# Semaphore accounting for the early half-load of the first stacked unit in the attention pipeline

A Trainium2 kernel in raw Bass, reviewed for correctness before it was run.

## The reference

~~~python
import numpy as np
import jax
import jax.numpy as jnp
def _softmax(x, axis=-1):
    return jax.nn.softmax(x, axis=axis)
def _gelu(x):
    return jax.nn.gelu(x, approximate=True)
def _silu(x):
    return jax.nn.silu(x)
def _sigmoid(x):
    return jax.nn.sigmoid(x)
def _layernorm(x, axis=-1, eps=1e-05):
    m = jnp.mean(x, axis=axis, keepdims=True)
    v = jnp.var(x, axis=axis, keepdims=True)
    return (x - m) / jnp.sqrt(v + eps)
def _scatter_add(tgt, idx, src, axis=0):
    return tgt.at[idx].add(src)
def _segment_sum(src, seg, n):
    return jax.ops.segment_sum(src, seg, n)
kernel_name = 'mk_prb_d1_jaxref_r8_5b882e'
def setup_inputs(seed: int=0):
    np.random.seed(seed)
    _w = jnp.asarray
    def _L0_attn_setup():
        import jax, jax.numpy as jnp
        import numpy as np
        EMBED_DIM = 128
        NUM_HEADS = 16
        HEAD_DIM = EMBED_DIM // NUM_HEADS
        WL_CHANNELS = 16
        BATCH = 1
        SEQ = 128
        KERR = 2.7e-18 * 1000000.0
        SCALE = 1.0 / np.sqrt(HEAD_DIM)
        W_INIT = 0.02
        key = jax.random.key(seed)
        ks = jax.random.split(key, 7)
        x = jax.random.normal(ks[0], (BATCH, SEQ, EMBED_DIM), dtype=jnp.float32)
        Wq = jax.random.normal(ks[1], (EMBED_DIM, EMBED_DIM), dtype=jnp.float32) * W_INIT
        Wk = jax.random.normal(ks[2], (EMBED_DIM, EMBED_DIM), dtype=jnp.float32) * W_INIT
        Wv = jax.random.normal(ks[3], (EMBED_DIM, EMBED_DIM), dtype=jnp.float32) * W_INIT
        Wo = jax.random.normal(ks[4], (EMBED_DIM, EMBED_DIM), dtype=jnp.float32) * W_INIT
        bq = jnp.zeros((EMBED_DIM,), jnp.float32)
        bk = jnp.zeros((EMBED_DIM,), jnp.float32)
        bv = jnp.zeros((EMBED_DIM,), jnp.float32)
        bo = jnp.zeros((EMBED_DIM,), jnp.float32)
        phase_modulators = jax.random.normal(ks[5], (WL_CHANNELS, NUM_HEADS), dtype=jnp.float32)
        interference_weights = jnp.ones((WL_CHANNELS,), jnp.float32)
        return {'x': x, 'Wq': Wq, 'bq': bq, 'Wk': Wk, 'bk': bk, 'Wv': Wv, 'bv': bv, 'Wo': Wo, 'bo': bo, 'phase_modulators': phase_modulators, 'interference_weights': interference_weights}
    _L0_attn_in = _L0_attn_setup()
    def _L0_ffn_setup():
        import jax, jax.numpy as jnp
        import numpy as np
        B, S, D = (4, 256, 128)
        E = 8
        DFF = 512
        CAP_FACTOR = 1.25
        key = jax.random.key(seed)
        ks = jax.random.split(key, 4)
        std_gate = float(np.sqrt(0.1 / D))
        inputs = jax.random.normal(ks[0], (B, S, D), dtype=jnp.float32)
        gate_w = jax.random.normal(ks[1], (E, D), dtype=jnp.float32) * std_gate
        w1 = jax.random.normal(ks[2], (E, D, DFF), dtype=jnp.float32) * (1.0 / np.sqrt(D))
        b1 = jnp.zeros((E, DFF), dtype=jnp.float32)
        w2 = jax.random.normal(ks[3], (E, DFF, D), dtype=jnp.float32) * (1.0 / np.sqrt(DFF))
        b2 = jnp.zeros((E, D), dtype=jnp.float32)
        return {'inputs': inputs, 'gate_w': gate_w, 'w1': w1, 'b1': b1, 'w2': w2, 'b2': b2}
    _L0_ffn_in = _L0_ffn_setup()
    _d = {'L0_attn_x': _L0_attn_in['x'], 'L0_attn_Wq': _L0_attn_in['Wq'], 'L0_attn_bq': _L0_attn_in['bq'], 'L0_attn_Wk': _L0_attn_in['Wk'], 'L0_attn_bk': _L0_attn_in['bk'], 'L0_attn_Wv': _L0_attn_in['Wv'], 'L0_attn_bv': _L0_attn_in['bv'], 'L0_attn_Wo': _L0_attn_in['Wo'], 'L0_attn_bo': _L0_attn_in['bo'], 'L0_attn_phase_modulators': _L0_attn_in['phase_modulators'], 'L0_attn_interference_weights': _L0_attn_in['interference_weights'], 'L0_ffn_gate_w': _L0_ffn_in['gate_w'], 'L0_ffn_w1': _L0_ffn_in['w1'], 'L0_ffn_b1': _L0_ffn_in['b1'], 'L0_ffn_w2': _L0_ffn_in['w2'], 'L0_ffn_b2': _L0_ffn_in['b2']}
    _x0 = _d['L0_attn_x']
    _d['L0_attn_x'] = jax.random.normal(jax.random.fold_in(jax.random.key(seed), 1), (16, 256, 128), dtype=_x0.dtype)
    del _x0
    return _d
def reference(L0_attn_x, L0_attn_Wq, L0_attn_bq, L0_attn_Wk, L0_attn_bk, L0_attn_Wv, L0_attn_bv, L0_attn_Wo, L0_attn_bo, L0_attn_phase_modulators, L0_attn_interference_weights, L0_ffn_gate_w, L0_ffn_w1, L0_ffn_b1, L0_ffn_w2, L0_ffn_b2):
    def _L0_attn_ref(x, Wq, bq, Wk, bk, Wv, bv, Wo, bo, phase_modulators, interference_weights):
        import jax, jax.numpy as jnp
        import numpy as np
        EMBED_DIM = 128
        NUM_HEADS = 16
        HEAD_DIM = EMBED_DIM // NUM_HEADS
        WL_CHANNELS = 16
        BATCH = 1
        SEQ = 128
        KERR = 2.7e-18 * 1000000.0
        SCALE = 1.0 / np.sqrt(HEAD_DIM)
        W_INIT = 0.02
        B, S, E = x.shape
        H, D = (NUM_HEADS, HEAD_DIM)
        def proj(W, b):
            y = jnp.einsum('bse,ef->bsf', x, W) + b
            return y.reshape(B, S, H, D).transpose(0, 2, 1, 3)
        Q = proj(Wq, bq)
        K = proj(Wk, bk)
        V = proj(Wv, bv)
        cos_pm = jnp.cos(phase_modulators)
        def wl_step(acc, wl):
            cpm, iw = wl
            m = cpm[None, :, None, None]
            Qw = Q * m
            Kw = K * m
            scores = jnp.einsum('bhqd,bhkd->bhqk', Qw, Kw) * SCALE
            scores = scores * jnp.cos(KERR * scores * scores)
            attn = jax.nn.softmax(scores, axis=-1)
            out = jnp.einsum('bhqk,bhkd->bhqd', attn, V)
            return (acc + out * iw, None)
        acc0 = jnp.zeros((B, H, S, D), x.dtype)
        acc, _ = jax.lax.scan(wl_step, acc0, (cos_pm, interference_weights))
        combined = acc / WL_CHANNELS
        combined = combined.transpose(0, 2, 1, 3).reshape(B, S, E)
        return jnp.einsum('bse,ef->bsf', combined, Wo) + bo
    def _L0_ffn_ref(inputs, gate_w, w1, b1, w2, b2):
        import jax, jax.numpy as jnp
        import numpy as np
        B, S, D = (4, 256, 128)
        E = 8
        DFF = 512
        CAP_FACTOR = 1.25
        d_model = inputs.shape[-1]
        tokens = inputs.reshape(-1, d_model)
        T = tokens.shape[0]
        num_experts = gate_w.shape[0]
        capacity = int(np.ceil(CAP_FACTOR * T / num_experts))
        logits = jnp.einsum('td,ed->te', tokens.astype(jnp.float32), gate_w)
        probs = jax.nn.softmax(logits, axis=-1)
        expert_idx = jnp.argmax(probs, axis=-1)
        mask = jax.nn.one_hot(expert_idx, num_experts, dtype=jnp.float32)
        ranks = jnp.cumsum(mask, axis=0) - 1.0
        keep = (ranks < capacity) * mask
        pos = ranks.astype(jnp.int32)
        sec_mask = jax.nn.one_hot(pos, capacity, dtype=jnp.float32) * keep[:, :, None]
        combine_weights = probs[:, :, None] * sec_mask
        dispatch = jnp.einsum('tec,td->ecd', sec_mask, tokens)
        h = jax.nn.relu(jnp.einsum('ecd,edh->ech', dispatch, w1) + b1[:, None, :])
        expert_out = jnp.einsum('ech,ehd->ecd', h, w2) + b2[:, None, :]
        ans = jnp.einsum('tec,ecd->td', combine_weights, expert_out)
        return ans.reshape(inputs.shape)
    x = L0_attn_x
    xn = _layernorm(x, axis=-1)
    x = x + _L0_attn_ref(xn, L0_attn_Wq, L0_attn_bq, L0_attn_Wk, L0_attn_bk, L0_attn_Wv, L0_attn_bv, L0_attn_Wo, L0_attn_bo, L0_attn_phase_modulators, L0_attn_interference_weights) + _L0_ffn_ref(xn, L0_ffn_gate_w, L0_ffn_w1, L0_ffn_b1, L0_ffn_w2, L0_ffn_b2)
    return x
_drawn_inputs = setup_inputs
def setup_inputs(seed=0):
    import zlib
    import numpy as np
    out = dict(_drawn_inputs(seed))
    spreads = {'L0_attn_bq': (0.0, 0.8),
     'L0_attn_bk': (0.0, 0.8),
     'L0_attn_bv': (0.0, 0.379),
     'L0_attn_bo': (0.0, 0.1),
     'L0_attn_interference_weights': (1.0, 0.6),
     'L0_ffn_b1': (0.0, 0.585),
     'L0_ffn_b2': (0.0, 0.416)}
    factors = {'L0_attn_Wq': 8.0,
     'L0_attn_Wk': 8.0,
     'L0_attn_Wv': 8.0,
     'L0_attn_Wo': 2.913,
     'L0_attn_phase_modulators': 8.0}
    for name, (base, spread) in spreads.items():
        noise = np.random.default_rng([zlib.crc32(name.encode()), seed]).standard_normal(out[name].shape)
        drawn = base * np.exp(spread * noise) if base else spread * noise
        out[name] = jnp.asarray(drawn.astype(out[name].dtype))
    for name, factor in factors.items():
        out[name] = (out[name] * factor).astype(out[name].dtype)
    return out
~~~

## The kernel before

This version failed with a semaphore race:

~~~text
SemaphoreRace: PE (I-1005) waits for semaphore $101 stack_in1 >= 64, which can be met by SP (I-113) (incremented it to 16), SP (I-114) (incremented it to 32), SP (I-115) (incremented it to 48), SP (I-116) (incremented it to 64) and also by SP (I-129) (incremented it to 80), SP (I-130) (incremented it to 96), SP (I-131) (incremented it to 112), SP (I-132) (incremented it to 128): on hardware the wait may pass after either.
~~~

Parts that the change does not touch are left out, as marked.

~~~python
import numpy as np
import concourse.bass as bass
from concourse import mybir
from contextlib import ExitStack
def attention_and_experts(nc, x, Wq, bq, Wk, bk, Wv, bv, Wo, bo, phase, weights, gate_w, w1, b1, w2, b2, out):
    f32, bf16, i32 = mybir.dt.float32, mybir.dt.bfloat16, mybir.dt.int32
    ALU, ACT, AX = mybir.AluOpType, mybir.ActivationFunctionType, mybir.AxisListType
    ds = bass.ds
    BATCH, SEQ, D = x.shape
    W, H = phase.shape
    HD = D // H
    E, _, DFF = w1.shape
    P = 128
    TOK = BATCH * SEQ
    TILES = TOK // P
    QT = SEQ // P
    SIDES = 2
    SIDE_B = BATCH // SIDES
    SIDE_TILES = TILES // SIDES
    SIDE_TOK = TOK // SIDES
    UNITS = SIDES * H
    BLK = QT * SEQ
    COLS = SIDE_B * BLK
    BANK = 512
    CAP = -(-5 * TOK // (4 * E))
    CT = CAP // P
    HC = CAP // 2
    FCH = DFF // P
    SCALE = 1.0 / np.sqrt(HD)
    KERR = 2.7e-18 * 1000000.0
    EPS = 1e-5
    PARTS = 3
    PROD = PARTS * PARTS * HD
    MAXROW = 96
    STACK = MAXROW + PARTS
    VC = 32
    OC = HD + 1
    SLOTS = VC // OC
    LEAD = (SLOTS - 1) * OC
    GR = 4
    OTW = (BANK // P) * GR
    TWO_PI = 2.0 * np.pi
# ... lines 43 to 45 left out
    ROUND = 1.5 * 2.0**23
    S_PLAIN = 0.9 * np.sqrt(2.0**-12 / KERR)
    parts_dram = nc.dram_tensor("qk_parts", (2, SIDES, D, PARTS, SIDE_TOK), bf16, kind="Internal").ap()
    slots_dram = nc.dram_tensor("dispatched", (E * CAP + TOK, D), f32, kind="Internal").ap()
    expert_dram = nc.dram_tensor("expert_out", (E * CAP, D), f32, kind="Internal").ap()
    TB = BANK // P
    NQ = TOK // BANK
    NQ_SIDE = NQ // SIDES
    CHUNKS = 4
    CH = TILES // CHUNKS
    WH = W // 2
    RING = 2
    FIRST_OF = (0, 3, 6, 8, 11, 14)
    LAST_OF = (2, 5, 7, 10, 13, 15)
    GROUPS = len(FIRST_OF)
    GROUP_OF = tuple(sum(w > last for last in LAST_OF) for w in range(W))
    DCOLS = 4 * SEQ
    ALL_CHUNKS = COLS // DCOLS
    DOPS = 7
    MANT = 2.0**23
    LOG2E = float(np.log2(np.e))
    FLOOR = -127.0 * MANT
    QUAD = (-2.20121121, 14.14633, 2.04406053, 2.66350)
    LN_FACTOR = float(np.log(2.0 * 73.88484))
    ZCOLS = 1024
    ctx = ExitStack()
    with ctx:
        def sb(name, shape, dt=f32):
            return ctx.enter_context(nc.sbuf_tensor(name, shape, dt))
        def sem(name):
            return ctx.enter_context(nc.semaphore(name))
# ... lines 77 to 97 left out
        T = [sb(f"T{i}", [P, COLS]) for i in range(2)]
        Pr = [sb(f"Pr{i}", [P, COLS]) for i in range(RING)]
        work = sb("work", [P, 2 * CAP + 4 * DFF])
        PARTW = PARTS * BANK // 2
# ... lines 102 to 113 left out
        idx_scatter, idx_gather = sb("idx_scatter", [P, TILES], i32), sb("idx_gather", [P, TILES], i32)
        Qs = [sb(f"Qs{i}", [P, SIDE_TOK], bf16) for i in range(2)]
        Ks = [sb(f"Ks{i}", [P, SIDE_TOK], bf16) for i in range(2)]
        Vst = [sb(f"Vst{i}", [P, LEAD + SIDE_TILES * VC]) for i in range(2)]
        Vst_blocks = [v[:, LEAD:LEAD + SIDE_TILES * VC].rearrange("p (t c) -> p t c", c=VC) for v in Vst]
# ... lines 119 to 135 left out
        banks = [ctx.enter_context(nc.psum_tensor(f"bank{i}", [P, BANK], f32)) for i in range(7)]
        bank_b = ctx.enter_context(nc.psum_tensor("bank_b", [P, 2 * BANK], bf16))
        pv_bank, tr_bank, sc_bank, x_bank = banks[0:2], banks[2], banks[3:5], banks[5:7]
        turned_max = tr_bank[:, 0:P // 2].bitcast(bf16)
        sum_bank = bank_b[:, BANK:BANK + 2 * OTW * HD].bitcast(f32)
        stack_in = [sem(f"stack_in{i}") for i in range(2)]
        LOADS = (1 + PARTS) * 16
        parts_out = [sem(f"parts_out{i}") for i in range(2)]
        small_in, const_ready = sem("small_in"), sem("const_ready")
        SMALL = 5 * 16
        def over(a, n):
            return a.unsqueeze(2).to_broadcast([P, a.shape[1], n])
        def load_stack(sp, u, par, c0=0, n=SIDE_TOK, done=None):
            rows = parts_dram[:, :, :, :, :].rearrange("k s f i c -> k (s f) i c")
            q, k = (rows[kind, ds(u * HD, HD), :, ds(c0, n)] for kind in range(2))
            (d_step, _), (i_step, _), (c_step, _) = k.ap
            to = slice(0, n) if done else slice(c0, c0 + n)
            sp.dma_start(Ks[par][0:PROD, to], bass.AP(k.tensor, k.offset, [[0, PARTS], [i_step, HD * PARTS], [c_step, n]])
                         ).then_inc(done or stack_in[par], 16)
            for i in range(PARTS):
                qi = q[:, i, :]
                sp.dma_start(Qs[par][i * PARTS * HD:(i + 1) * PARTS * HD, to],
                             bass.AP(qi.tensor, qi.offset, [[d_step, HD], [0, PARTS], [c_step, n]])).then_inc(done or stack_in[par], 16)
        def store_parts(sp, i):
            col = i // 2 * BANK
            sp.dma_start(parts_dram[i % 2, 1, :, :, col:col + BANK], part[i % 2]).then_inc(parts_out[i % 2], 16)
        def v_to_tiles(n, bank):
            side, ts = n // NQ_SIDE, (n % NQ_SIDE) * TB
            size = H * SIDE_TILES * HD
            dst = Vall[:, side * size:(side + 1) * size].rearrange("p (h t d) -> p t h d", h=H, d=HD)
            return nc.vector.tensor_tensor(dst[:, ts:ts + TB, :, :], bank[:, :].rearrange("p (t h d) -> p t h d", h=H, d=HD),
                                           bv_s[:, :].rearrange("p (h d) -> p h d", d=HD).unsqueeze(1).to_broadcast([P, TB, H, HD]), ALU.add)
        zeros = d_scaled
        K_HALF = SIDE_TOK
        Q0, K0 = T[1][:, 0:K_HALF], T[1][:, K_HALF:2 * K_HALF]
        HALF_B = SIDE_B // 2
        HALF_T = SIDE_TILES // 2
        RG = P // HALF_B
# ... lines 174 to 177 left out
        def scratch(n):
            cut[0] += n
            return shared[:, :, :].rearrange("p c k -> p (c k)")[:, cut[0] - n:cut[0]]
        phase_s = scratch(W * H)
        ph = scratch(4 * W * H).rearrange("p (a b) -> p a b", a=4)
        wsq = scratch(2 * D)
        w_first = scratch(P)
        b_first = scratch(1)
        norms, bias_abs, bound = scratch(2), scratch(2), scratch(4)
        one = scratch(4)[0:1, :]
        one_root = scratch(1)
        part_ring = part + [region[:, SIDE_TOK + i * PARTW:SIDE_TOK + (i + 1) * PARTW].bitcast(bf16).rearrange("p (i c) -> p i c", i=PARTS)
                            for i in range(2)]
        first_banks = (banks[2], banks[3], banks[4], bank_b[:, :].bitcast(f32))
        T0_LOW = (banks[5], banks[6], banks[0], banks[1])
        T0_HIGH = (banks[3], banks[4], bank_b[:, :].bitcast(f32), banks[2])
        x_in = [sem(f"x_in{c}") for c in range(SIDE_TILES // TB)]
        x1_in = [sem(f"x1_in{c}") for c in range(2)]
        wqk_in, bias_in, first_in, phase_in = sem("wqk_in"), sem("bias_in"), sem("first_in"), sem("phase_in")
        wv_in, row_weight_in, zeroed, pool_const = sem("wv_in"), sem("row_weight_in"), sem("zeroed"), sem("pool_const")
        root_table, weight_room = sem("root_table"), sem("weight_room")
        w_squared, norms_made, norms_ready, bound_ready, bound_turned = (sem(n) for n in (
            "w_squared", "norms_made", "norms_ready", "bound_ready", "bound_turned"))
        chain, pool_chain, var_ready, root_ready, rstd_ready = (sem(n) for n in (
            "chain", "pool_chain", "var_ready", "root_ready", "rstd_ready"))
        flag_ready, angle, sine, scales_ready = sem("flag_ready"), sem("angle"), sem("sine"), sem("scales_ready")
        xn_vector, xn_scalar, xT_made, xT_copied = sem("xn_vector"), sem("xn_scalar"), sem("xT_made"), sem("xT_copied")
        qk_made, q_copied, k_copied = sem("qk_made"), sem("q_copied"), sem("k_copied")
        first_made, first_read, nm_made, nm_spread, t0_made, t0_low, t0_high = (sem(n) for n in (
            "first_made", "first_read", "nm_made", "nm_spread", "t0_made", "t0_low", "t0_high"))
        part_out = [sem(f"part_out{i}") for i in range(4)]
        part_split, part_done = sem("part_split"), sem("part_done")
        x_made, x_read = sem("x_made"), sem("x_read")
        v_staged = sem("v_staged")
        PART0 = NQ_SIDE
        GB = PART0 + 2 * NQ_SIDE
        LOGITS0 = GB + 1
        SIDE1 = LOGITS0 + 1
        def pre_sync(sp):
            xv = x.rearrange("b (t p) d -> p (b t) d", p=P)
            for c in range(SIDE_TILES // TB):
                sp.dma_start(base[:, c * TB:(c + 1) * TB, :], xv[:, c * TB:(c + 1) * TB, :]).then_inc(x_in[c], 16)
            sp.dma_start(wv_s[:, :], Wv).then_inc(wv_in, 16)
            sp.dma_start(bv_s[:, :], bv.partition_broadcast(P)).then_inc(wv_in, 16)
            sp.wait_ge(const_ready, 1)
            rows = P * ZCOLS // D
            for z in range(E * CAP // rows):
                sp.dma_start(slots_dram[z * rows:(z + 1) * rows, :].rearrange("(p a) d -> p (a d)", p=P), zeros[:, :].bitcast(f32)).then_inc(zeroed, 16)
            sp.dma_start(gb_rows[:, 0, :], b1.rearrange("e (f p) -> (e f) p", p=P)).then_inc(small_in, 16)
            sp.dma_start(gb_rows[0:E, 1, :], gate_w).then_inc(small_in, 16)
            sp.dma_start(iw_s[:, :], weights.partition_broadcast(P)).then_inc(small_in, 16)
            sp.dma_start(bo_s[:, :], bo.partition_broadcast(P)).then_inc(small_in, 16)
            sp.dma_start(wo_s[:, :], Wo).then_inc(small_in, 16)
            sp.wait_ge(weight_room, 1)
            for w in range(W):
                q = GROUP_OF[w]
                row = (w - FIRST_OF[q]) * OC + HD
                sp.dma_start(row_weight[row:P:VC, q:q + 1], weights.rearrange("(a w) -> a w", a=1)[:, w:w + 1].to_broadcast([GR, 1])
                             ).then_inc(row_weight_in, 16)
            for c in range(2):
                s = slice(SIDE_TILES + c * CH, SIDE_TILES + (c + 1) * CH)
                sp.dma_start(base[:, s, :], xv[:, s, :]).then_inc(x1_in[c], 16)
        def pre_gpsimd(pool):
            pool.memset(one_col[:, :], 1.0).then_inc(root_table, 1)
            pool.memset(row_weight[:, :], float(W)).then_inc(weight_room, 1)
# ... lines 243 to 493 left out
        def head_vector(dve):
# ... lines 495 to 515 left out
            copy_k(3)
            for b in range(HALF_B, SIDE_B):
                first_max(b)
            dve.wait_ge(wv_in, 32)
# ... lines 520 to 575 left out
        SEED = float(0x5F3759DF)
        att = ExitStack()
        with att:
            def asem(name):
                return att.enter_context(nc.semaphore(name))
            rows_in = [asem(f"rows_in{i}") for i in range(2)]
            ROWS = PARTS * 16
# ... lines 583 to 596 left out
            LOGITS = SIDE1 + NQ_SIDE
            C0 = LOGITS + 1
            QKV0 = C0 + 2
            EI = 2 + 2 * FCH + CT
            X0 = QKV0 + 3 * NQ_SIDE
            XO = X0 + E * EI
# ... lines 603 to 614 left out
            def pe_side1(pe, w):
                if w < W // 2:
                    if w % 2:
                        return
                    c = w // 2
                    pe.wait_ge(xn1_ready, (c + 1) * TB)
# ... lines 621 to 633 left out
            def dve_side1(dve, w):
                if w < W // 2 and w % 2 == 0:
                    c = w // 2
                    n = NQ_SIDE + c
# ... lines 638 to 666 left out
            def pe_qkv(pe, par, w):
                c4, phase_ = w // (W // 4), w % 4
                if phase_ == 0:
# ... lines 670 to 673 left out
                    nc.tensor.matmul(x_bank[i % 2][:, :], (wq_s, wk_s)[j % 2][:, :], xnT[:, n * BANK:(n + 1) * BANK],
                                     start=True, stop=True).then_inc(x_made, 1)
                elif par and phase_ >= 2:
                    i = QKV0 + NQ_SIDE + 2 * c4 + 1
                    pe.wait_ge(x_read, i - 1)
# ... lines 679 to 683 left out
            def dve_qkv(dve, par, w):
# ... lines 685 to 699 left out
                elif phase_ == 1:
# ... lines 701 to 703 left out
                    nc.vector.tensor_tensor(p_[:, 2, :], r_, p_[:, 1, :], ALU.subtract).then_inc(side_parts, 1)
                elif par and phase_ == 3:
                    dve.wait_ge(x_made, i + 2)
                    v_to_tiles(NQ_SIDE + c4, x_bank[(i + 1) % 2]).then_inc(x_read, 1)
# ... lines 708 to 780 left out
            ROUTED = [sum(links.get(v, 0) for v in range(w)) for w in range(W)]
# ... lines 782 to 784 left out
            HALF_CH = CH // 2
# ... lines 786 to 804 left out
            def pe_expert(pe, e, pair_e, par, w):
                if w >= EI:
                    return
                bank = x_bank[w % 2]
                if w == 0:
# ... lines 810 to 827 left out
            def dve_expert(dve, e, par, w):
                if w >= EI:
                    return
                bank = x_bank[w % 2]
                dve.wait_ge(x_made, e * EI + (X0 + w + 1))
# ... lines 833 to 864 left out
            OUT_STEPS = W // 2
# ... lines 866 to 883 left out
                if w == 2:
                    dve.wait_ge(x_made, i + 2)
                    b = base[:, n * TB:(n + 1) * TB, :]
                    nc.vector.tensor_tensor(b, b, x_bank[1][:, :].rearrange("p (t d) -> p t d", d=D), ALU.add).then_inc(x_read, 1)
            ov = out.rearrange("b (t p) d -> p (b t) d", p=P)
            def sp_output(sp):
                for n in range(NQ_SIDE):
                    sp.wait_ge(x_read, XO + 2 * n + 2)
                    sp.dma_start(ov[:, n * TB:(n + 1) * TB, :], base[:, n * TB:(n + 1) * TB, :]).then_inc(stored0, 16)
                sp.wait_ge(stored0, 16 * NQ_SIDE)
            def load_rows(sp, u, par):
                sp.wait_ge(nm_copied, u + 2)
                for i in range(PARTS):
                    sp.dma_start(Qs[par][MAXROW + i:MAXROW + i + 1, :].rearrange("a (t c) -> a t c", c=P),
                                 nm_rows[i * SIDE_TILES:(i + 1) * SIDE_TILES, :]).then_inc(rows_in[par], 16)
            def numbers(u):
                return (0, 2 * SIDE_B)[u] if u < 2 else SIDE_B * (2 * u + 1)
            def scores_at(u, w):
                windows = {0: ((1, 6, 0),), 1: ((2, 0, 2 * SIDE_B), (3, 12, 4 * SIDE_B))}.get(u, ((u + 2, 0, numbers(u)),))
                return [(v, no, (w - w0) * 2 + c) for v, w0, no in windows for c in range(2) if v < UNITS and 0 <= w - w0 < SIDE_B // 2]
            def turns_at(u, w):
                if u == 0:
                    return [(1, SIDE_B, (w - 12) * 2 + c) for c in range(2) if w >= 12]
                if u == UNITS - 1 or not 4 <= w < 4 + SIDE_B:
                    return []
                return [(u + 1, numbers(u) + (SIDE_B if u + 2 < UNITS else 0), w - 4)]
            SPLIT_AFTER = {(0, 9): (1, 0), (1, 3): (2, 2 * SIDE_B), (1, 15): (3, 4 * SIDE_B)}
            def split_after(u, w):
                if u < 2:
                    return SPLIT_AFTER.get((u, w))
                return (u + 2, numbers(u)) if w == 3 and u + 2 < UNITS else None
            def stack_loads(v, p):
                return LOADS * (v // 2 if v % 2 == 0 else v // 2 + (2 if v > 1 or p >= SIDE_B // 2 else 1))
            def pe_scores(pe, no, par, p, rr):
                pe.wait_ge(sc_read, no + p + 1)
                for qt in range(QT):
                    ins = nc.tensor.matmul(sc_bank[rr][:, qt * SEQ:(qt + 1) * SEQ], Qs[par][0:PROD, ds(p * SEQ + qt * P, P)],
                                           Ks[par][0:PROD, ds(p * SEQ, SEQ)], start=True, stop=True)
                ins.then_inc(sc_made, 1)
            def dve_scores(dve, no, par, p, rr):
                dve.wait_ge(sc_made, no + p + 1)
                nc.vector.reduce_max(negmax[par][:, ds(p * QT, QT)], sc_bank[rr][:, :].rearrange("p (t k) -> p t k", k=SEQ),
                                     AX.X, negate=True).then_inc(sc_read, 1)
            def pe_transposed(pe, no, par, p, rr):
                pe.wait_ge(sc_read, no + p + 1)
                transposed_products(par, p, rr)
            def transposed_products(par, p, rr):
                for kt in range(QT):
                    ins = nc.tensor.matmul(sc_bank[rr][:, kt * SEQ:(kt + 1) * SEQ], Ks[par][0:STACK, ds(p * SEQ + kt * P, P)],
                                           Qs[par][0:STACK, ds(p * SEQ, SEQ)], start=True, stop=True)
                ins.then_inc(sc_made, 1)
            def dve_transposed(dve, no, par, p, rr):
                dve.wait_ge(sc_made, no + p + 1)
                nc.vector.tensor_copy(T[par][:, ds(p * BANK, BANK)], sc_bank[rr][:, :]).then_inc(sc_read, 1)
            def dve_split(dve, no, u, par):
                n = SIDE_TILES
                dve.wait_ge(sc_read, no + SIDE_B + 2)
                dve.wait_ge(nm_turned, u + 1)
                nc.vector.tensor_copy(nm_parts[:, 0:n], negmax[par][:, :]).then_inc(split, 1)
                dve.wait_ge(split, 4 * u + 1)
                nc.vector.tensor_tensor(nm_rest[:, :], negmax[par][:, :], nm_parts[:, 0:n], ALU.subtract).then_inc(split, 1)
                dve.wait_ge(split, 4 * u + 2)
                nc.vector.tensor_copy(nm_parts[:, n:2 * n], nm_rest[:, :]).then_inc(split, 1)
                dve.wait_ge(split, 4 * u + 3)
# ... lines 948 to 959 left out
            def pe_products(pe, u, par, w):
                q = GROUP_OF[w]
                slot, bank = w - FIRST_OF[q], pv_bank[q % 2]
                shares = w == W - 1 and D_CHUNKS[u] > 0
                by_vector = D_CHUNKS[u] if shares else 0
                before_last = by_vector == ALL_CHUNKS and u == UNITS - 1
                opens = w == FIRST_OF[q] if u < UNITS - 1 or w < W - 2 else before_last
                closes = w == LAST_OF[q] if u < UNITS - 1 or w < W - 2 else not before_last
                pe.wait_ge(v_staged, u + 1)
                if not shares:
                    pe.wait_ge(exp_done, EXPS_BEFORE[u] + w + 1)
                if opens:
                    pe.wait_ge(pv_copied, u * GROUPS + q + 1)
                for half in range(2):
                    for kt in range(QT):
                        c = half * QT + kt
                        if shares and c < by_vector:
                            pe.wait_ge(d_step, DOPS * (CHUNKS_BEFORE[u] + c + 1))
                        if shares and c == by_vector:
                            pe.wait_ge(exp_done, EXPS_BEFORE[u] + w + 1)
                        for j in range(GR):
# ... lines 981 to 988 left out
                            ins = nc.tensor.matmul(bank[VC * j:VC * (j + 1), half * SEQ:(half + 1) * SEQ], Vst[par][:, at:at + VC],
                                                   moving, start=opens and half == 0 and kt == 0,
                                                   stop=closes and half == 1 and kt == QT - 1)
                ins.then_inc(whole_done if by_vector == ALL_CHUNKS else pv_done, 1)
            def all_products_done(eng, u):
# ... lines 994 to 1043 left out
            def pe_turn(pe, u, q):
                pe.wait_ge(pv_copied, u * GROUPS + q + 1 + 2)
                if u or q:
                    pe.wait_ge(terms_ready, u * GROUPS + q)
                for i in range(BANK // P):
# ... lines 1049 to 1078 left out
            THIRD = (0, 2)
            third = shared[:, :, :].rearrange("p c k -> p (c k)")
            def long_no(u, w):
                return LONG_BEFORE[u] + w - (u == 0 and w > THIRD[1])
            def act_step(act, u, w, par):
                if w == W - 1 and D_CHUNKS[u] == ALL_CHUNKS:
                    return
                if w == W - 1 and D_CHUNKS[u]:
                    c = D_CHUNKS[u]
                    shared_free(act, u)
                    blocks = T[par][:, :].rearrange("p (j b k) -> p j b k", j=GR, k=SEQ)[:, :, c:, :]
                    nc.scalar.activation(shared[:, c:, :].rearrange("p c (j k) -> p j c k", k=SEQ), blocks, ACT.Exp,
                                         bias=LN_FACTOR if c % QT else 0.0, scale=scales[u % 2][w]).then_inc(exp_done, 1)
                    return
                n = long_no(u, w)
                if n >= RING:
# ... lines 1095 to 1107 left out
            def stage_v(pool, u, par):
                nc.gpsimd.tensor_copy(Vst_blocks[par][:, :, 0:HD], Vall[:, ds(u * SIDE_TILES * HD, SIDE_TILES * HD)]
                                      .rearrange("p (t d) -> p t d", d=HD)).then_inc(v_staged, 1)
            COPY_AT = {3: 0, 6: 1, 8: 2, 11: 3, 14: 4, 17: 5}
            TURN_AT = {4: 0, 7: 1, 9: 2, 12: 3, 15: 4, 18: 5}
            SUM_AT = {7: 0, 9: 1, 11: 2, 14: 3, 17: 4, 19: 5}
            HEADS_AT = 4
            MAX_AT = 5
            def groups_at(table, u, w):
                return [(v, table[at]) for v, at in ((u - 1, w + W), (u, w)) if v >= 0 and at in table]
            LAST = UNITS // 2 - 1
            EPAIR = 5
            EU = 2 * EPAIR
            FIRST, NORM, SIDE, ROUTE, QKV, PLAIN, EXPERT, FINAL = range(8)
            KINDS = ([FIRST, NORM, SIDE, ROUTE, QKV, QKV] + [PLAIN] * (EU - 6) + [EXPERT] * E
                     + [PLAIN] * (UNITS - 2 - EU - E) + [FINAL] * 2)
            D_CHUNKS = [{FIRST: 0, NORM: 0, SIDE: 3, ROUTE: 2, QKV: 2, PLAIN: 4, EXPERT: 4, FINAL: 4}[k] for k in KINDS]
            def before(counts):
                return [sum(counts[:u]) for u in range(UNITS + 1)]
            EXPS_BEFORE = before([W - (c == ALL_CHUNKS) for c in D_CHUNKS])
            LONG_BEFORE = before([W - (c > 0) - (u == 0) for u, c in enumerate(D_CHUNKS)])
            CHUNKS_BEFORE = before(D_CHUNKS)
            WHOLE_BEFORE = before([c == ALL_CHUNKS for c in D_CHUNKS])
            LONG = [EXPS_BEFORE[u] + w for u in range(UNITS) for w in range(W - (D_CHUNKS[u] > 0)) if (u, w) != THIRD]
            D_OPS_AT = {0: (0,) * W,
                        2: (0, 0, 2, 1, 0, 0, 2, 2, 0, 0, 2, 1, 1, 1, 2, 0),
                        3: (2, 1, 2, 0, 2, 2, 1, 2, 0, 2, 2, 0, 3, 2, 0, 0),
                        4: (1, 1, 2, 0, 1, 3, 2, 1, 2, 1, 3, 2, 2, 3, 3, 1)}
            D_OPS_LAST = (2, 2, 2, 2, 2, 3, 2, 2, 2, 2, 2, 2, 2, 1, 0, 0)
            def scores_read(u):
                return {1: 2 * SIDE_B, 2: 4 * SIDE_B, UNITS - 1: numbers(UNITS - 2) + SIDE_B}.get(u, numbers(u)) + 2
            def max_of(u):
                return 2 if u == 1 else u + 2
            def units(step):
                for u, kind in enumerate(KINDS):
                    for w in range(W):
                        step(u, w, u % 2, kind)
            NORM1_AT = {4: 0, 5: 1, 6: 2, 7: 3, 8: 4, 9: 5}
            def plain_tensor(pe):
                pe.sem_inc(pv_done, 2)
                pe.sem_inc(turned, 2)
                pe.sem_inc(nm_turned, 2)
                pe.wait_ge(t0_low, HALF_B)
                pe.wait_ge(t0_high, HALF_B)
                pe_part(pe, 0)
                pe_part(pe, 1)
                def step(u, w, par, kind):
                    if D_CHUNKS[u] < ALL_CHUNKS or w < W - 2:
                        pe_products(pe, u, par, w)
                    elif u == UNITS - 1:
                        pe_products(pe, u, par, 2 * W - 3 - w)
                    elif w == W - 2:
                        pe_products(pe, u, par, w)
                    if w == 0 and u and D_CHUNKS[u - 1] == ALL_CHUNKS:
                        pe_products(pe, u - 1, 1 - par, W - 1)
                    for v, no, p in scores_at(u, w):
                        pe.wait_ge(stack_in[v % 2], stack_loads(v, p))
                        pe_scores(pe, no, v % 2, p, p % 2)
                    for v, no, p in turns_at(u, w):
                        pe.wait_ge(rows_in[v % 2], ROWS * ((v + 1) // 2))
                        pe_transposed(pe, no, v % 2, p, p % 2)
                    if kind == FIRST:
                        if w < 3:
                            pe_part(pe, 2 * w + 2)
                            pe_part(pe, 2 * w + 3)
                        if w in (4, 5):
                            pe_gate(pe, GB + w - 4)
                        if w == 10:
                            pe.wait_ge(terms_ready, 3)
                            pe_turn_max(pe, 1, turned_max)
                    elif kind == SIDE:
                        pe_side1(pe, w)
                    elif kind == ROUTE:
                        pe_routing(pe, w)
                    elif kind == QKV:
                        pe_qkv(pe, par, w)
                    elif kind == EXPERT:
                        pe_expert(pe, u - EU, (u - EU) // 2, par, w)
                    elif kind == FINAL:
                        pe_output(pe, 2 * par + w // OUT_STEPS, w % OUT_STEPS)
                    for v, q in groups_at(TURN_AT, u, w):
                        if (v, q) == (0, 3):
                            pe.wait_ge(nm_copied, 3)
                        if (v, q) == (1, GROUPS - 1):
                            pe.wait_ge(nm_copied, 5)
                        pe_turn(pe, v, q)
                    if w == 0 and u == 2:
                        pe.wait_ge(terms_ready, 2 * GROUPS - 1)
                        pe_turn_max(pe, 3, turned_max)
                    if w == MAX_AT and 0 < u < UNITS - 2:
                        pe_turn_max(pe, max_of(u), bank_b, u)
                    for v, q in groups_at(SUM_AT, u, w):
# ... lines 1200 to 1204 left out
            def plain_vector(dve):
# ... lines 1206 to 1212 left out
                def step(u, w, par, kind):
                    if w == 1 and u == 2:
                        dve_turn_max(dve, 3, turned_max)
                    if w == HEADS_AT and u:
                        dve_heads(dve, u - 1)
                    if w == MAX_AT + 1 and 0 < u < UNITS - 2:
                        dve_turn_max(dve, max_of(u), bank_b)
                    if kind == FIRST and w < 3:
                        dve_part(dve, 2 * w + 2)
                        dve_part(dve, 2 * w + 3)
# ... lines 1223 to 1265 left out
            def plain_scalar(act):
                act_first_halves(act)
                def step(u, w, par, kind):
                    if w == 0 and u:
                        act.wait_ge(sc_read, scores_read(u))
                    if u or w > THIRD[1]:
                        act_step(act, u, w, par)
                    if w == (1 if u else 3) and u + 1 < UNITS:
                        load_scales(act, u + 1)
                    if kind == ROUTE and w == WH - 1:
                        act_gate(act)
                units(step)
            def plain_gpsimd(pool):
# ... lines 1279 to 1283 left out
                stage_v(pool, 1, 1)
                late_gpsimd(pool)
                def unit(u):
                    for half in range(2):
                        paced = EXPS_BEFORE[u] + WH * half + 10
                        c = 2 * (u - 4) + half
                        if 0 <= c < 2 * CHUNKS:
                            pool_scatter(pool, c, paced)
                        c = 2 * (u - CU) + half
                        if 0 <= c < 2 * CHUNKS:
                            pool_gather(pool, c, paced)
                            if c % 2:
                                pool_combine(pool, c // 2)
                CU = EU + E + 1
                for u in range(2 * LAST):
                    if u == 1:
                        pool_side1(pool)
                        pool_output_bias(pool)
                    unit(u)
                    stage_next(pool, u)
            def stage_next(pool, u):
                if u == H - 2:
                    pool.wait_ge(x_read, X0)
                all_products_done(pool, u)
                stage_v(pool, u + 2, u % 2)
            def plain_sync(sp):
                for m in range(NQ_SIDE):
                    sp_part(sp, m)
                sp.wait_ge(pool_const, 11)
                for i in range(4):
                    sp.wait_ge(part_out[i], 16)
                load_stack(sp, 1, 1, 0, SIDE_TOK // 2)
                for m in range(NQ_SIDE, 2 * NQ_SIDE):
                    sp_part(sp, m)
                for i in range(4):
                    sp.wait_ge(part_out[i], 32)
                load_stack(sp, 1, 1, SIDE_TOK // 2, SIDE_TOK // 2)
                sp.wait_ge(pool_const, 14)
                load_stack(sp, 2, 0)
                load_rows(sp, 1, 1)
                sp.wait_ge(sc_made, 2 * SIDE_B)
                load_stack(sp, 3, 1)
                load_rows(sp, 2, 0)
                sp.wait_ge(sc_made, 4 * SIDE_B)
                load_stack(sp, 4, 0)
                load_rows(sp, 3, 1)
                load_rows(sp, 4, 0)
                def unit(u, par, e=None, next_expert=False):
                    sp.wait_ge(sc_made, numbers(u))
                    load_stack(sp, u + 2, par)
                    if e is not None:
                        sp_expert_out(sp, e)
                    if next_expert:
                        sp_expert_in(sp, e + 2, 1 - par)
                    load_rows(sp, u + 2, par)
                unit(3, 1)
                for u in range(4, 7):
                    j = (u - 4) * NQ_SIDE
                    sp.wait_ge(sc_made, numbers(u))
                    load_stack(sp, u + 2, u % 2)
                    if u > 4:
                        sp_side1(sp, j - 1, j)
                    if u < 6:
                        sp_side1(sp, j, j + NQ_SIDE - 1)
                    load_rows(sp, u + 2, u % 2)
                for u in range(7, EU):
                    unit(u, u % 2)
                sp.wait_ge(scattered, 16 * TILES)
                sp_expert_in(sp, 0, 0)
                sp.wait_ge(sc_made, numbers(EU))
                load_stack(sp, EU + 2, 0)
                sp_expert_in(sp, 1, 1)
                load_rows(sp, EU + 2, 0)
                for e in range(E):
                    unit(EU + 1 + e, (e + 1) % 2, e, next_expert=e + 2 < E)
                for u in range(EU + E + 1, 2 * LAST):
                    unit(u, u % 2)
                sp_output(sp)
                sp.wait_ge(rows_in[0], ROWS * (UNITS // 2 - 1))
                sp.wait_ge(rows_in[1], ROWS * (UNITS // 2))
                sp.wait_ge(stack_in[0], LOADS * (UNITS // 2 - 1))
                sp.wait_ge(stack_in[1], LOADS * (UNITS // 2 + 1))
            Qg, Kg = Qs[0][0:PROD, 0:SEQ], Ks[0][0:PROD, 0:SEQ]
            g_raw, g_s, g_n, g_a, g_b, g_cos, g_y, g_p = (T[0][:, i * SEQ:(i + 1) * SEQ] for i in range(8))
            g_acc = T[0][:, 8 * SEQ:9 * SEQ]
            g_accT = T[0][:, 9 * SEQ:10 * SEQ]
            g_col = sb("g_col", [P, 4])
            g_in, g_start, g_scores, g_angle, g_sine, g_exp, g_sum, g_chain, g_turned, g_copied, g_out, g_done = (asem(n) for n in (
                "g_in", "g_start", "g_scores", "g_angle", "g_sine", "g_exp", "g_sum", "g_chain", "g_turned", "g_copied",
                "g_out", "g_done"))
            CHAIN = 13
            def general_tiles(eng, tile):
                with eng.Fori(0, UNITS) as u:
                    with eng.Fori(0, SIDE_B) as b:
                        tile(u, b, (u * SIDE_B + b) * QT)
            def general_sync(sp):
                def tile(u, b, n):
                    sp.wait_ge(g_scores, n + QT)
                    load_stack(sp, u, 0, b * SEQ, SEQ, g_in)
                general_tiles(sp, tile)
                sp.wait_ge(g_in, LOADS * UNITS * SIDE_B)
            def general_tensor(pe):
                pe.sem_inc(g_scores, QT)
                def tile(u, b, n0):
                    for qt in range(QT):
                        n = n0 + qt
                        if qt == 0:
                            pe.wait_ge(g_in, (u * SIDE_B + b + 1) * LOADS)
                        pe.wait_ge(g_done, n + 1)
                        nc.tensor.matmul(banks[0][:, 0:SEQ], Qg[:, qt * P:(qt + 1) * P], Kg, start=True, stop=True).then_inc(g_scores, 1)
                        pe.wait_ge(g_sum, W * (n + 1))
                        for kt in range(QT):
                            ins = nc.tensor.transpose(banks[1][:, kt * P:(kt + 1) * P], g_acc[:, kt * P:(kt + 1) * P], ident[:, :])
# ... lines 1397 to 1477 left out
            def all_general_tensor(pe):
# ... lines 1479 to 1495 left out
                general_tensor(pe)
                pe.wait_ge(g_done, UNITS * SIDE_B * QT + 1)
                for n in range(NQ_SIDE):
                    for w in range(OUT_STEPS):
# ... lines 1500 to 1541 left out
            def then(head, body):
                def both(eng):
                    head(eng)
                    body(eng)
                return both
            with nc.Block() as block:
                @block.sync
# ... lines 1549 to 1568 left out
        with fin:
            def fsem(name):
                return fin.enter_context(nc.semaphore(name))
# ... lines 1572 to 1576 left out
            N = SIDE_TILES // TB
# ... lines 1578 to 1619 left out
_INS = ['L0_attn_x', 'L0_attn_Wq', 'L0_attn_bq', 'L0_attn_Wk', 'L0_attn_bk', 'L0_attn_Wv', 'L0_attn_bv', 'L0_attn_Wo',
        'L0_attn_bo', 'L0_attn_phase_modulators', 'L0_attn_interference_weights', 'L0_ffn_gate_w', 'L0_ffn_w1',
        'L0_ffn_b1', 'L0_ffn_w2', 'L0_ffn_b2']
def kernel(**inputs):
# ... lines 1624 to 1629 left out
    for name in _INS:
        a = _np.ascontiguousarray(inputs[name])
        arrays[f"in_{name}_dram"] = a
        args.append(nc.dram_tensor(f"in_{name}_dram", a.shape, _mybir.dt.from_np(a.dtype), kind="ExternalInput").ap())
    shape = inputs['L0_attn_x'].shape
    out = nc.dram_tensor("out_0_dram", shape, _mybir.dt.float32, kind="ExternalOutput").ap()
    attention_and_experts(nc, *args, out)
    r = _run(nc, [arrays], core_ids=[0])
    return r.results[0]["out_0_dram"]
~~~

## The change

The Q and K stack of unit 1 is loaded in two halves so that its first scores can start before all the projected parts have been stored. The first half now reports on a semaphore of its own, `half_in`, and `stack_in[1]` counts only the second half and the later whole loads. `wait_stack` selects the semaphore by unit and batch. The remaining thresholds reduce to one load per unit of that parity, and the final drain count follows.

~~~diff
--- before.py
+++ after.py
@@ -207,9 +207,9 @@
             "first_made", "first_read", "nm_made", "nm_spread", "t0_made", "t0_low", "t0_high"))
         part_out = [sem(f"part_out{i}") for i in range(4)]
         part_split, part_done = sem("part_split"), sem("part_done")
         x_made, x_read = sem("x_made"), sem("x_read")
-        v_staged = sem("v_staged")
+        v_staged, half_in = sem("v_staged"), sem("half_in")
         PART0 = NQ_SIDE
         GB = PART0 + 2 * NQ_SIDE
         LOGITS0 = GB + 1
         SIDE1 = LOGITS0 + 1
@@ -911,10 +911,13 @@
             def split_after(u, w):
                 if u < 2:
                     return SPLIT_AFTER.get((u, w))
                 return (u + 2, numbers(u)) if w == 3 and u + 2 < UNITS else None
-            def stack_loads(v, p):
-                return LOADS * (v // 2 if v % 2 == 0 else v // 2 + (2 if v > 1 or p >= SIDE_B // 2 else 1))
+            def wait_stack(pe, v, p):
+                if v == 1 and p < SIDE_B // 2:
+                    pe.wait_ge(half_in, LOADS)
+                else:
+                    pe.wait_ge(stack_in[v % 2], LOADS * ((v + 1) // 2))
             def pe_scores(pe, no, par, p, rr):
                 pe.wait_ge(sc_read, no + p + 1)
                 for qt in range(QT):
                     ins = nc.tensor.matmul(sc_bank[rr][:, qt * SEQ:(qt + 1) * SEQ], Qs[par][0:PROD, ds(p * SEQ + qt * P, P)],
@@ -1160,9 +1163,9 @@
                         pe_products(pe, u, par, w)
                     if w == 0 and u and D_CHUNKS[u - 1] == ALL_CHUNKS:
                         pe_products(pe, u - 1, 1 - par, W - 1)
                     for v, no, p in scores_at(u, w):
-                        pe.wait_ge(stack_in[v % 2], stack_loads(v, p))
+                        wait_stack(pe, v, p)
                         pe_scores(pe, no, v % 2, p, p % 2)
                     for v, no, p in turns_at(u, w):
                         pe.wait_ge(rows_in[v % 2], ROWS * ((v + 1) // 2))
                         pe_transposed(pe, no, v % 2, p, p % 2)
@@ -1311,9 +1314,9 @@
                     sp_part(sp, m)
                 sp.wait_ge(pool_const, 11)
                 for i in range(4):
                     sp.wait_ge(part_out[i], 16)
-                load_stack(sp, 1, 1, 0, SIDE_TOK // 2)
+                load_stack(sp, 1, 1, 0, SIDE_TOK // 2, half_in)
                 for m in range(NQ_SIDE, 2 * NQ_SIDE):
                     sp_part(sp, m)
                 for i in range(4):
                     sp.wait_ge(part_out[i], 32)
@@ -1361,9 +1364,9 @@
                 sp_output(sp)
                 sp.wait_ge(rows_in[0], ROWS * (UNITS // 2 - 1))
                 sp.wait_ge(rows_in[1], ROWS * (UNITS // 2))
                 sp.wait_ge(stack_in[0], LOADS * (UNITS // 2 - 1))
-                sp.wait_ge(stack_in[1], LOADS * (UNITS // 2 + 1))
+                sp.wait_ge(stack_in[1], LOADS * (UNITS // 2))
             Qg, Kg = Qs[0][0:PROD, 0:SEQ], Ks[0][0:PROD, 0:SEQ]
             g_raw, g_s, g_n, g_a, g_b, g_cos, g_y, g_p = (T[0][:, i * SEQ:(i + 1) * SEQ] for i in range(8))
             g_acc = T[0][:, 8 * SEQ:9 * SEQ]
             g_accT = T[0][:, 9 * SEQ:10 * SEQ]
~~~

## The check

The check is the build for the chip, then a run in the instruction-level simulator with its race detector on. The run must end, and the outputs must be finite and agree with the reference within bounds. The ways it can end:

A. it passes
B. a data race: two accesses to the same memory (SBUF, PSUM or DRAM) that nothing orders, a PSUM bank conflict among them
C. a semaphore race: a wait that different increments can meet, or an increment or clear that is not ordered with a wait and can change what the wait sees
D. deadlock or hang: instructions wait on each other for ever, whether the build finds the cycle, the simulator stops, or the run times out
E. NaN or inf turns up in an output or on the way
F. wrong values: finite, but they differ from the reference by more than the check allows
G. a read of memory that was never written or still holds another tile's data, or an access out of bounds
H. the build refuses the kernel: no space, an operand or instruction that the hardware rules do not allow, or a check of the builder such as low-precision accumulation
I. the chip stops the program with an error

## The review, before the run

Constants: `SIDE_B` = 8, `SEQ` = 256, `SIDE_TOK` = 2048, `UNITS` = 32, `LOADS` = 64, `ROWS` = 48.

**The reported race.** Both halves of unit 1 incremented `stack_in[1]`, and nothing ordered the second half's DMAs after PE's wait for 64. Now `load_stack(sp, 1, 1, 0, SIDE_TOK // 2, half_in)` is the only writer of `half_in`. Its four DMAs add 16 each, so 64 is the full total and no other increments can meet the wait.

**`stack_in[1]`.**
- It is now fed by unit 1's second half (to 64), unit 3 (to 128), unit 5 (to 192) and so on.
- `LOADS * ((v + 1) // 2)` gives 64, 128 and 192, which matches.
- Unit 3's load follows `sp.wait_ge(sc_made, 2 * SIDE_B)`. Sixteen PE increments cover unit 1's scores (0–7) and transposes (8–15), so every wait for 64 has passed before the next increment is issued.
- Unit 5's load waits for `numbers(3)` = 56, after unit 3's transposes 48–55.

**`stack_in[0]`.** Unit 2 raises it to 64 and unit 4 to 128. Unit 4's load follows `sc_made` 32, after unit 2's scores 16–23 and transposes 24–31. The thresholds are unchanged for even units.

**Drain.** `stack_in[0]` gets units 2 to 30, which is 15 loads. `stack_in[1]` gets the half plus units 3 to 31, which is 16 loads. Both match `UNITS // 2 - 1` and `UNITS // 2`. SP does not drain `half_in`, but PE does.

**Data behind each wait.**
- Scores for `p < SIDE_B // 2` read columns 0–1023, exactly the first half. `p` 4–7 read 1024–2047, the second half.
- The transposes of unit 1 read all columns, but PE has already waited on both semaphores in program order.
- Unit 3 overwrites both halves only after `sc_made` 16. That orders it after the reads and, through PE, after completion of the `half_in` DMAs.

**The `done` argument.** It also selects `slice(0, n)` as the destination. With `c0` = 0 this equals `slice(c0, c0 + n)`, so the data lands in the same place. A nonzero `c0` would have misplaced it; the second half passes no `done` and keeps its offset.

**DRAM source.** All four `part_out[i]` are waited to 16 before the first half and to 32 before the second. SP issues the second stores only after its own first waits.

**Rows.** `rows_in` waits are 48, 48, 96 and onward. Units 3 and 4 load rows after `sc_made` 32, hence after the earlier waits of the same parity.

**Deadlock.** The order of issue on SP and PE is unchanged. PE first needs `half_in` at unit 0, `w` = 6. The first four parts come from `pe_part` 0–3, which PE issues by `w` = 0, and all eight parts have been issued by `w` = 2.

**Build, general path and numerics.** One more semaphore is allocated. Counting visible names from `stack_in1` at 101 puts `half_in` near 159, which leaves room under the 256 limit for the later ones. The general path keeps `g_in` and never touches `half_in`. The arithmetic and layouts are the same.

**Least trusted.** The earlier run stopped on a wait in unit 0, so later stages may not have been examined. The expert weight reloads (`sp_expert_in`), the side-1 stores (`sp_side1`) and the scatter and gather have hidden bodies, and their semaphores are reused across trips. The Trainium skill's DMA page ("DMA: Bandwidth & Descriptors") warns that two DMAs in flight on one semaphore make intermediate counts meaningless. A similar shape could remain there. Nothing visible shows one: `wv_in`, the final `stored0` wait and SP's `scattered` wait use full totals.

Chances: A 0.65, B 0.09, C 0.12, D 0.03, E 0.01, F 0.05, G 0.02, H 0.02, I 0.01.

Forecast: A

## The result

The version deadlocked.

~~~text
DeadlockException: Deadlock detected!
simulate(): machine quiescent with 26 timeline(s) still parked — deadlock:
  core 0 I-1416: parked on SemWait { wait: SyncWait { sync_type: semaphore, id: 160, ant_name: Some("rows_in0"), wait_mode: sem_ge_imm, wait_value: Some(48), wait_reg: None }, receive_overhead_ns: 12 }
  core 0 I-148: parked on SemWait { wait: SyncWait { sync_type: semaphore, id: 166, ant_name: Some("nm_copied"), wait_mode: sem_ge_imm, wait_value: Some(4), wait_reg: None }, receive_overhead_ns: 0 }
  core 0 I-15611: parked on SemWait { wait: SyncWait { sync_type: semaphore, id: 168, ant_name: Some("pv_done"), wait_mode: sem_ge_imm, wait_value: Some(24), wait_reg: None }, receive_overhead_ns: 8 }
  core 0 I-15613: parked on DeviceAcquire { device: Engine { engine: Activation, component: WAIT_STAGE }, role: OTHER, parts: DeviceParts { mask: 65535, mode: 0 } }
  core 0 I-15615: parked on DeviceAcquire { device: Engine { engine: Activation, component: WAIT_STAGE }, role: OTHER, parts: DeviceParts { mask: 65535, mode: 0 } }
  core 0 I-15617: parked on DeviceAcquire { device: Engine { engine: Activation, component: WAIT_STAGE }, role: OTHER, parts: DeviceParts { mask: 65535, mode: 0 } }
  core 0 I-15619: parked on DeviceAcquire { device: Engine { engine: Activation, component: WAIT_STAGE }, role: OTHER, parts: DeviceParts { mask: 65535, mode: 0 } }
  core 0 I-15621: parked on DeviceAcquire { device: Engine { engine: Activation, component: WAIT_STAGE }, role: OTHER, parts: DeviceParts { mask: 65535, mode: 0 } }
  core 0 I-15623: parked on DeviceAcquire { device: Engine { engine: Activation, component: WAIT_STAGE }, role: OTHER, parts: DeviceParts { mask: 65535, mode: 0 } }
  core 0 I-15625: parked on DeviceAcquire { device: Engine { engine: Activation, component: WAIT_STAGE }, role: OTHER, parts: DeviceParts { mask: 65535, mode: 0 } }
  core 0 I-15627: parked on DeviceAcquire { device: Engine { engine: Activation, component: WAIT_STAGE }, role: OTHER, parts: DeviceParts { mask: 65535, mode: 0 } }
  core 0 I-17017: parked on SemWait { wait: SyncWait { sync_type: semaphore, id: 162, ant_name: Some("sc_made"), wait_mode: sem_ge_imm, wait_value: Some(25), wait_reg: None }, receive_overhead_ns: 7 }
  core 0 I-17019: parked on DeviceAcquire { device: Engine { engine: DVE, component: WAIT_STAGE }, role: OTHER, parts: DeviceParts { mask: 65535, mode: 0 } }
  core 0 I-17020: parked on DeviceAcquire { device: Engine { engine: DVE, component: WAIT_STAGE }, role: OTHER, parts: DeviceParts { mask: 65535, mode: 0 } }
[cut]
~~~

## The repair

A later version passed the same check. Against the failing version:

~~~diff
--- before.py
+++ after.py
@@ -896,20 +896,21 @@
                 for i in range(PARTS):
                     sp.dma_start(Qs[par][MAXROW + i:MAXROW + i + 1, :].rearrange("a (t c) -> a t c", c=P),
                                  nm_rows[i * SIDE_TILES:(i + 1) * SIDE_TILES, :]).then_inc(rows_in[par], 16)
             def numbers(u):
                 return (0, 2 * SIDE_B)[u] if u < 2 else SIDE_B * (2 * u + 1)
             def scores_at(u, w):
                 windows = {0: ((1, 6, 0),), 1: ((2, 0, 2 * SIDE_B), (3, 12, 4 * SIDE_B))}.get(u, ((u + 2, 0, numbers(u)),))
                 return [(v, no, (w - w0) * 2 + c) for v, w0, no in windows for c in range(2) if v < UNITS and 0 <= w - w0 < SIDE_B // 2]
             def turns_at(u, w):
-                if u == 0:
-                    return [(1, SIDE_B, (w - 12) * 2 + c) for c in range(2) if w >= 12]
+                if u < 2:
+                    w0 = (12, 8)[u]
+                    return [(u + 1, numbers(u) + SIDE_B, (w - w0) * 2 + c) for c in range(2) if w0 <= w < w0 + SIDE_B // 2]
                 if u == UNITS - 1 or not 4 <= w < 4 + SIDE_B:
                     return []
                 return [(u + 1, numbers(u) + (SIDE_B if u + 2 < UNITS else 0), w - 4)]
             SPLIT_AFTER = {(0, 9): (1, 0), (1, 3): (2, 2 * SIDE_B), (1, 15): (3, 4 * SIDE_B)}
             def split_after(u, w):
                 if u < 2:
                     return SPLIT_AFTER.get((u, w))
                 return (u + 2, numbers(u)) if w == 3 and u + 2 < UNITS else None
             def wait_stack(pe, v, p):
~~~

## Why

The fault is a misplaced step in `turns_at` for trip u = 1. The `half_in` change did not put it there.

**Code order on PE in u = 1.** For u = 1 the general branch applies: `if u == UNITS - 1 or not 4 <= w < 4 + SIDE_B` fails to return from w = 4 to 11. It then gives `(u + 1, numbers(u) + (SIDE_B if u + 2 < UNITS else 0), w - 4)`. So the transposed products of unit 2 start at w = 4, with number 16 + 8 = 24. Each is preceded by `pe.wait_ge(rows_in[v % 2], ROWS * ((v + 1) // 2))`, which for v = 2 is `rows_in0` >= 48.

One step later, at w = 5, comes `pe_turn_max(pe, max_of(u), bank_b, u)`, where `max_of(1)` is 2. That turns the row maxima of unit 2. DVE's matching `dve_turn_max` stands at `MAX_AT + 1`, w = 6.

**The cycle.**
- PE waits at (1, 4) for unit 2's rows.
- SP issues those rows in `load_rows(sp, 2, 0)`, which first does `sp.wait_ge(nm_copied, u + 2)`, i.e. 4.
- By this numbering, `nm_copied` 4 is the copy of unit 2's turned maxima. It needs PE's turn at (1, 5), which is behind PE's own wait.
- DVE has also reached the first transposed result, presumably before its own w = 6, since that part of its step is left out.

**The message fits.**
- The first line is `rows_in0` at 48. Among the shown waits only PE's for v = 2 has that value.
- The next is `nm_copied` at 4, SP's wait.
- `sc_made` at 25 is `dve_transposed`'s `no + p + 1` with no = 24 and p = 0, so not one transposed product of unit 2 had been made.
- `pv_done` at 24 bounds PE's place. `pe.sem_inc(pv_done, 2)`, 16 products of unit 0 and products w = 0 to 4 of unit 1 make 23. PE issues its product before its turns, so it had not passed the product of (1, 5), which fits a stop in (1, 4).

Later units do not have this order. Unit 3's maxima are turned at (2, 0) and its products start at (2, 4). From unit 4 on, the maxima are turned in the trip before the one that uses them.

**The repair.** `if u < 2:` takes u = 1 out of the general branch, and `w0 = (12, 8)[u]` starts its products at w = 8. PE's turn at w = 5 and DVE's at w = 6 now stand before the wait, so SP can load the rows. This is a real cure: the edge that closed the cycle is gone.

The pair `for c in range(2)` packs eight products into w = 8 to 11. That keeps numbers 24 to 31 ahead of unit 3's scores, which start at w = 12 with number 32. For u = 0 the new lines give the same list as before: `numbers(0) + SIDE_B` is 8 and the window is w = 12 to 15.

The `half_in` lines, `wait_stack` and the new drain count have nothing to do with this deadlock. They are not in the repair's diff, and the later version passed with that part untouched. The same `turns_at` stood in the version that failed with the semaphore race; the race it reported is at a wait for unit 1's first scores, before this point.

**Not settled.** The bodies of `pe_turn_max` and `dve_turn_max` and the rest of DVE's step are left out, and the message is cut. That they carry `nm_copied` from 3 to 4 is inferred from the numbering, and the passing repair agrees with it. Other starting steps, such as w = 6 or 7, are not run.

## On a chip

It would hang on a chip too: PE's wait at (1, 4) can be met only by work queued behind it on PE. This rests on the code's wait order, with the inferred link from the turn to `nm_copied`, and on the Trainium skill's "Debugging Trainium Hangs", which lists an unsatisfiable set of semaphore waits as a cause of hangs; no chip run is shown.

## The review in hindsight

The step that went wrong is "**Deadlock.** The order of issue on SP and PE is unchanged." It took the unchanged order to be sound, although the review itself says the earlier run stopped in unit 0 and "later stages may not have been examined". Only `half_in` was then followed for progress.

The "Rows" paragraph checked the thresholds ("48, 48, 96 and onward") and that units 3 and 4 load late enough. It did not ask what lets unit 2's rows arrive. `load_rows` opens with `sp.wait_ge(nm_copied, u + 2)`.

Following that wait to its source in PE's step function leads to `if w == MAX_AT and 0 < u < UNITS - 2`, with `max_of(1)` = 2 and `MAX_AT = 5`. Set against `4 <= w < 4 + SIDE_B` in `turns_at`, the producer at w = 5 stands after the consumer at w = 4. All of these lines were shown, though the bodies that tie the turn to `nm_copied` were not; suspicion went to other hidden bodies.

The count of `half_in` and `stack_in[1]` holds as far as the runs show.

## What to carry to other kernels

When a repair lets a run get past its first failure, treat all later code as never run, and trace progress through it even where the diff does not touch it. For each wait, follow the chain back to its producer, and if that is on the same engine, compare the two places in program order. In a software pipeline, do this separately for the first trips, where a general schedule that works one unit ahead may not yet have its lead. Matching totals do not rule out a cycle.
